# A change to a kernel

A Trainium2 kernel in Tile. Each change is traced through the code before it is run; then its result is given, and at the end why.

## The inputs

From the reference program:

~~~python
kernel_name = 'mk_prb_d2_jaxref_r8_2dc23b'
~~~

The reference program's inputs, by name, type and shape:

~~~text
L0_attn_x: float32 [4, 1024, 128]
L0_attn_Wq: float32 [128, 128]
L0_attn_bq: float32 [128]
L0_attn_Wkv: float32 [16, 128]
L0_attn_bkv: float32 [16]
L0_attn_Wo: float32 [128, 128]
L0_attn_bo: float32 [128]
L0_ffn_q_w: float32 [1024, 128]
L0_ffn_k_w: float32 [1024, 128]
L0_ffn_v_w: float32 [64, 128, 128]
L0_ffn_o_w: float32 [64, 128, 128]
L0_ffn_sel_v_w: float32 [64, 128]
L0_ffn_sel_o_w: float32 [64, 128]
L0_ffn_route_scale: float32 [1]
L1_attn_Wq: float32 [128, 128]
L1_attn_bq: float32 [128]
L1_attn_Wk: float32 [128, 128]
L1_attn_bk: float32 [128]
L1_attn_Wv: float32 [128, 128]
L1_attn_bv: float32 [128]
L1_attn_Wo: float32 [128, 128]
L1_attn_bo: float32 [128]
L1_attn_proj: float32 [16, 64, 8]
L1_ffn_gate_w: float32 [128, 8]
L1_ffn_gate_b: float32 [8]
L1_ffn_w1: float32 [8, 128, 512]
L1_ffn_b1: float32 [8, 512]
L1_ffn_w2: float32 [8, 512, 128]
L1_ffn_b2: float32 [8, 128]
L1_ffn_ws1: float32 [128, 512]
L1_ffn_bs1: float32 [512]
L1_ffn_ws2: float32 [512, 128]
L1_ffn_bs2: float32 [128]
~~~

## The kernel

This version passes the check below. Parts that the changes do not touch are left out, as marked.

~~~python
from contextlib import ExitStack
import concourse.bass as bass
import concourse.tile as tile
from concourse import bass_isa, mybir
from concourse.bass import ds, ts
from concourse.masks import make_identity
from concourse._compat import with_exitstack
F32 = mybir.dt.float32
BF16 = mybir.dt.bfloat16
AF = mybir.ActivationFunctionType
ALU = mybir.AluOpType
AX = mybir.AxisListType
PSUM = bass.MemoryType.PSUM
P = 128
B, T, D = 4, 1024, 128
NT = T // P
EPS_LN = 1e-5
NH, HD = 16, 8
NG = NH // 4
NPART = 3
# ... lines 21 to 27 stand in the diff
FNORM = HD ** -0.25
FRATIO = FJ ** -0.5
EPS_FEAT, EPS_DEN = 1e-4, 1e-2
ME, MH = 8, 512
MHC = MH // P
TC = 512
def bcast(ap, n):
    ap = ap.unsqueeze(len(ap.shape))
    return ap.to_broadcast(list(ap.shape[:-1]) + [n])
@with_exitstack
# ... lines 38 to 49 stand in the diff
    x = [fixed([P, NT, D], f"x{b}") for b in range(B)]
    def load_x(b):
        nc.sync.dma_start(x[b], a["x"][b].rearrange("(n p) d -> p n d", p=P))
    load_x(0)
    ident = fixed([P, P], "ident")
    make_identity(nc, ident)
    identb = const.tile([P, P], BF16, tag="identb", name="identb")
    nc.vector.tensor_copy(identb, ident)
    eps_ln = fixed([P, 1], "eps_ln")
    nc.gpsimd.memset(eps_ln, EPS_LN)
    first = fixed([P, SE], "first")
    for e in range(SE):
        nc.gpsimd.memset(first[:, e : e + 1], float(SE - e))
    sel = fixed([P, 2 * SH * SE], "sel")
    nc.sync.dma_start(sel[:, 0 : SH * SE], a["sel_vT"])
    nc.sync.dma_start(sel[:, SH * SE :], a["sel_oT"])
    rs = fixed([P, 1], "rs")
    nc.sync.dma_start(rs, a["route_scale"].unsqueeze(0).to_broadcast([P, 1]))
    wq0 = fixed([P, D], "wq0")
    nc.sync.dma_start(wq0, a["Wq0T"])
    bq0 = fixed([P, 1], "bq0")
    for g in range(NG):
# ... lines 72 to 74 left out
    wk0 = fixed([P, NSTACK], "wk0")
# ... lines 76 to 80 left out
    bk0 = fixed([NSTACK, 1], "bk0")
    nc.gpsimd.memset(bk0, 1.0)
    keep = fixed([NSTACK, 2], "keep")
    nc.gpsimd.memset(keep, 0.0)
    minus1 = fixed([P, HD], "minus1")
# ... lines 86 to 92 left out
    wv0 = fixed([P, HD], "wv0")
    nc.sync.dma_start(wv0, a["Wkv0T"][:, HD : 2 * HD])
    bv0 = fixed([P, HD], "bv0")
    nc.sync.dma_start(bv0, a["bkv0"][HD : 2 * HD].unsqueeze(0).to_broadcast([P, HD]))
    wo0 = fixed([P, D], "wo0")
    nc.sync.dma_start(wo0, a["Wo0T"])
# ... lines 99 to 105 stand in the diff
            st = pool.tile([P, 6], F32, tag="st", name=f"st{layer}_{b}_{n}", bufs=2)
            nc.vector.bn_stats(st, x[b][:, n, :])
            nc.vector.bn_aggr(mv[:, n, :], st)
            if n % 2:
                yield
        rstd = pool.tile([P, NT], F32, tag="rstd", name=f"rstd{layer}_{b}")
# ... lines 112 to 126 stand in the diff
        def new(n, shape):
            return pool.tile(shape, F32, tag="top_" + n, name=f"{name}_{n}")
        full = [P, groups, SE]
        fb = first.unsqueeze(1).to_broadcast(full)
        for k in range(2):
            m = new(f"m{k}", [P, groups])
            oh = new(f"oh{k}", full) if ohs[k] is None else ohs[k]
            r = new("r", [P, groups])
            nc.vector.tensor_reduce(m, v, axis=AX.X, op=ALU.max)
            nc.vector.tensor_tensor(oh, v, bcast(m, SE), ALU.is_equal)
            nc.vector.tensor_tensor(oh, oh, fb, ALU.mult)
            nc.vector.tensor_reduce(r, oh, axis=AX.X, op=ALU.max)
            nc.vector.tensor_tensor(oh, oh, bcast(r, SE), ALU.is_equal)
            if k == 0:
                nc.vector.scalar_tensor_tensor(v, oh, low, v, ALU.mult, ALU.add)
            found += [m, oh]
            yield
    def weigh(dst, oh0, w0, oh1, w1):
        nc.gpsimd.tensor_tensor(oh0, oh0, bcast(w0, SE), ALU.mult)
# ... lines 146 to 154 stand in the diff
                    nc.tensor.matmul(
                        pl[:, ts(c, P)], lhsT=xnT[b][:, ts(4 * q + c, P)], rhs=sel,
                        start=True, stop=True,
                    )
                pq = pr[:, 4 * q : 4 * q + 4, :].rearrange("p n k -> p (n k)")
                nc.vector.tensor_scalar(pq, pl, -87.0, None, ALU.max)
                nc.scalar.activation(pq, pq, AF.Exp, scale=-1.0)
                nc.vector.tensor_scalar(pq, pq, 1.0, None, ALU.add)
                nc.vector.reciprocal(pq, pq)
                yield
# ... lines 165 to 172 stand in the diff
            den = pre.tile([P, ng], F32, tag="den", name=f"den{b}")
            nc.vector.tensor_tensor(den, m0, m1, ALU.add)
            nc.vector.tensor_scalar(den, den, 1e-9, None, ALU.max)
            nc.vector.reciprocal(den, den)
            nc.vector.tensor_scalar(den, den, rs, None, ALU.mult)
            nc.vector.tensor_tensor(m0, m0, den, ALU.mult)
            nc.vector.tensor_tensor(m1, m1, den, ALU.mult)
            yield
            weigh(to, oh0, m0, oh1, m1)
            nc.gpsimd.tensor_tensor(
# ... lines 183 to 192 stand in the diff
            for c in range(2):
                ps = small(f"q0ps{b}_{c}")
                nc.tensor.matmul(
                    ps, lhsT=wq0, rhs=xnT[b][:, ts(c, 512)], start=True, stop=True
                )
                nc.vector.tensor_scalar(
                    qf[:, ts(c, 512)], ps, bq0, SCALING, ALU.add, ALU.mult
                )
            yield
            qp = at.tile([P, NPART, T], BF16, tag="qp0", name=f"qp0_{b}", bufs=1)
            nc.gpsimd.tensor_copy(qp[:, 0, :], qf)
            for i in range(1, NPART):
                nc.vector.tensor_tensor(qf, qf, qp[:, i - 1, :], ALU.subtract)
                nc.gpsimd.tensor_copy(qp[:, i, :], qf)
# ... lines 207 to 213 stand in the diff
                ps = small(f"k0ps{b}_{c}")
                nc.tensor.matmul(
                    ps[0:NSTACK, :], lhsT=wk0, rhs=xnT[b][:, ts(c, 512)], start=True, stop=True
                )
                nc.vector.tensor_scalar(
                    kf[:, ts(c, 512)], ps[0:NSTACK, :], bk0, None, ALU.add
                )
            yield
            nc.gpsimd.tensor_copy(ks, kf)
            for k in range(NPART - 1):
                nc.vector.scalar_tensor_tensor(
                    kf, ks, keep[:, k : k + 1], kf, ALU.mult, ALU.add
                )
                nc.gpsimd.tensor_copy(ks, kf)
                yield
            va = at.tile([P, NT, 32], F32, tag="va0", name=f"va0_{b}")
            nc.gpsimd.memset(va[:, :, HD + 1 :], 0.0)
            nc.gpsimd.memset(va[:, :, HD : HD + 1], 1.0)
            ps = small(f"v0ps{b}")
            for n in range(NT):
                nc.tensor.matmul(
                    ps[:, ts(n, HD)], lhsT=xnT[b][:, ts(n, P)], rhs=wv0, start=True, stop=True
                )
            nc.vector.tensor_tensor(
                va[:, :, 0:HD], ps[:, 0 : NT * HD].rearrange("p (n d) -> p n d", d=HD),
                bv0.unsqueeze(1).to_broadcast([P, NT, HD]), ALU.add,
# ... lines 240 to 245 stand in the diff
            for i in range(NPART):
                for j in range(NPART):
                    r = 24 * i + HD * j
                    nc.sync.dma_start(
                        qs[r : r + HD],
                        qd[i, ts(g, 4 * HD), :].rearrange("(h d) t -> d h t", d=HD),
                    )
            queries[b, g] = qs
        def mqa_maxima(b, g):
# ... lines 255 to 280 stand in the diff
                for n4 in range(4):
                    nc.tensor.matmul(
                        pt[0 : NPART * 4, ts(n4, P)],
                        lhsT=nmp[:, 4 * c + n4].rearrange("p j i -> p (j i)"),
                        rhs=identb, start=True, stop=True,
                    )
                nc.vector.tensor_copy(nmT[:, ts(c, 512)], pt[0 : NPART * 4, :])
            for j in range(NPART):
                nc.sync.dma_start(qs[NPAIR + j : NPAIR + j + 1], nmT[4 * j : 4 * j + 4, :])
# ... lines 290 to 297 stand in the diff
                        sc = small(f"sT{b}_{g}_{c}_{kt}_{i}")
                        nc.tensor.matmul(
                            sc, lhsT=ks[:, ts(kt, P)], rhs=qs[:, i, ts(c, 512)],
# ... lines 301 to 319 stand in the diff
                pv = pt.rearrange("p (k i s) -> p k i s", i=4, s=32)
                rc = at.tile([P, 4, 4], F32, tag="rc0", name=f"rc0_{b}_{g}_{c}")
                nc.vector.reciprocal(rc, pv[:, :, :, HD])
                for s in range(2):
                    rows = slice(64 * s, 64 * s + 64)
                    to = ob[:, ts(g, 4), ts(c, 8), :].rearrange("u i (k s) d -> u s k i d", s=2)
                    nc.vector.tensor_tensor(
                        to[:, s], pv[rows, :, :, 0:HD], bcast(rc[rows], HD), ALU.mult
# ... lines 328 to 333 stand in the diff
                for k in range(8):
                    nc.tensor.transpose(
                        pt[:, ts(k, 64)], ob[:, 8 * q + k, :, :].rearrange("u h d -> u (h d)"),
                        ident[0:64, 0:64],
                    )
                nc.vector.tensor_copy(
# ... lines 340 to 345 stand in the diff
                for c in range(4):
                    nc.tensor.matmul(
                        po[:, ts(c, P)], lhsT=aTf[:, ts(4 * q + c, P)], rhs=wo0,
                        start=True, stop=True,
# ... lines 350 to 510 stand in the diff
    w1a = {}
    for n in ("Wq1T", "Wk1T", "Wv1T", "Wo1T"):
        w1a[n] = late([P, D], n)
        nc.sync.dma_start(w1a[n], a[n])
# ... lines 515 to 518 left out
    bv1 = late([P, D], "bv1")
    nc.sync.dma_start(bv1, a["bv1"].unsqueeze(0).to_broadcast([P, D]))
    hsum = late([P, NH], "hsum")
    nc.vector.tensor_reduce(
        hsum, ident.rearrange("p (h d) -> p h d", d=HD), axis=AX.X, op=ALU.add
    )
    nc.vector.tensor_scalar(hsum, hsum, 0.5, None, ALU.mult)
# ... lines 526 to 529 left out
    NB = ME + 2
    bias2 = late([NB, D], "bias2")
# ... lines 532 to 534 left out
    comb = late([P, B * NT, NB], "comb")
    w1 = fw.tile([P, ME + 1, MH], F32, tag="w1", name="w1")
    w2 = fw.tile([P, ME + 1, MHC, D], F32, tag="w2", name="w2")
# ... lines 538 to 542 left out
    with tc.tile_pool(name="pre1", bufs=2) as pre:
        for b in range(B):
            for _ in layernorm(1, b, pre):
                pass
        pl = small("router")
        for b in range(B):
            for n in range(NT):
                nc.tensor.matmul(
                    pl[:, ts(b * NT + n, ME)], lhsT=xnT[b][:, ts(n, P)], rhs=gw,
                    start=True, stop=True,
                )
        lg = pre.tile([P, B * NT, ME], F32, tag="lg", name="lg")
        nc.vector.tensor_tensor(
            lg, pl[:, 0 : B * NT * ME].rearrange("p (n e) -> p n e", e=ME),
            gb.unsqueeze(1).to_broadcast([P, B * NT, ME]), ALU.add,
        )
        found = []
        for _ in top_two(pre, lg, B * NT, -1e30, "r", found):
            pass
        m0, oh0, m1, oh1 = found
        ex = pre.tile([P, B * NT], F32, tag="ex", name="ex")
        nc.vector.tensor_tensor(ex, m1, m0, ALU.subtract)
        nc.scalar.activation(ex, ex, AF.Exp)
        nc.vector.tensor_scalar(m0, ex, 1.0, None, ALU.add)
        nc.vector.reciprocal(m0, m0)
        nc.vector.tensor_tensor(m1, ex, m0, ALU.mult)
        weigh(comb[:, :, 0:ME], oh0, m0, oh1, m1)
# ... lines 570 to 577 left out
    with tc.tile_pool(name="fa", bufs=2) as fa:
        bdf = bd.rearrange("p h j -> p (h j)")
        def features(b, n, srcT, sqT, name):
            dd = big(f"dd{name}")
# ... lines 582 to 586 left out
            dps = small(f"dg{name}")
# ... lines 588 to 591 left out
        for b in range(B):
            proj = {}
            for n, wn, bn in (("q", "Wq1T", "bq1"), ("k", "Wk1T", "bk1")):
                dT = fa.tile([P, T], F32, tag=n + "T1", name=f"{n}T1_{b}")
                sq = fa.tile([P, T], F32, tag=n + "sq1", name=f"{n}sq1_{b}")
                for c in range(2):
                    ps = small(f"{n}p1_{b}_{c}")
                    nc.tensor.matmul(
                        ps, lhsT=w1a[wn], rhs=xnT[b][:, ts(c, 512)], start=True, stop=True
                    )
                    nc.vector.tensor_scalar(
                        dT[:, ts(c, 512)], ps, bqk1[bn], FNORM, ALU.add, ALU.mult
                    )
                nc.gpsimd.tensor_tensor(sq, dT, dT, ALU.mult)
                proj[n] = dT, sq
            va = fa.tile([P, NT, NH, HD + 1], F32, tag="va1", name=f"va1_{b}")
            nc.gpsimd.memset(va[:, :, :, HD : HD + 1], 1.0)
            for q in range(2):
                ps = small(f"v1p_{b}_{q}")
                for c in range(4):
                    nc.tensor.matmul(
                        ps[:, ts(c, P)], lhsT=xnT[b][:, ts(4 * q + c, P)], rhs=w1a["Wv1T"],
                        start=True, stop=True,
                    )
                for c in range(4):
                    nc.vector.tensor_tensor(
                        va[:, 4 * q + c, :, 0:HD],
                        ps[:, ts(c, P)].rearrange("p (h d) -> p h d", d=HD),
                        bv1.rearrange("p (h d) -> p h d", d=HD), ALU.add,
                    )
            kf = fa.tile([P, NT, NH, FJ], F32, tag="kf", name=f"kf{b}", bufs=1)
            mk = fa.tile([P, NT, NH], F32, tag="mk", name=f"mk{b}")
            for n in range(NT):
                dd, dps = features(b, n, *proj["k"], f"k{b}_{n}")
                nc.vector.tensor_reduce(mk[:, n, :], dd, axis=AX.X, op=ALU.max)
                dg = fa.tile([P, NH], F32, tag="dgk", name=f"dgk{b}_{n}")
                nc.vector.tensor_copy(dg, dps)
                nc.vector.tensor_tensor(kf[:, n], dd, bcast(dg, FJ), ALU.subtract)
            mx = fa.tile([P, NH], F32, tag="mx", name=f"mx{b}")
            nc.vector.tensor_reduce(mx, mk.rearrange("p n h -> p h n"), axis=AX.X, op=ALU.max)
            stab = fa.tile([P, NH], F32, tag="stab", name=f"stab{b}")
            nc.gpsimd.partition_all_reduce(stab, mx, P, bass_isa.ReduceOp.max)
            for n in range(NT):
                nc.gpsimd.tensor_tensor(kf[:, n], kf[:, n], bcast(stab, FJ), ALU.subtract)
                kn = kf[:, n].rearrange("p h j -> p (h j)")
                nc.scalar.activation(kn, kn, AF.Exp)
                nc.vector.tensor_scalar(kn, kn, FRATIO, EPS_FEAT, ALU.mult, ALU.add)
            kvp = accum(f"kv{b}")
            W = 2 * (HD + 1)
            for pr in range(NH // 2):
                for n in range(NT):
                    nc.tensor.matmul(
                        kvp[:, ts(pr, W)],
                        lhsT=kf[:, n, ts(pr, 2), :].rearrange("p h j -> p (h j)"),
                        rhs=va[:, n, ts(pr, 2), :].rearrange("p h d -> p (h d)"),
# ... lines 647 to 651 left out
            for s in range(2):
                rows = slice(64 * s, 64 * s + 64)
                nc.vector.tensor_copy(kv[rows, :, s, :], kvv[rows, :, s, :])
            oT4 = None
            for n in range(NT):
                dd, dps = features(b, n, *proj["q"], f"q{b}_{n}")
                mq = fa.tile([P, NH], F32, tag="mq", name=f"mq{b}_{n}")
                nc.vector.tensor_reduce(mq, dd, axis=AX.X, op=ALU.max)
                nc.vector.tensor_tensor(mq, mq, dps, ALU.add)
                qf = fa.tile([P, NH, FJ], F32, tag="qf", name=f"qf{b}_{n}")
                nc.vector.tensor_tensor(qf, dd, bcast(mq, FJ), ALU.subtract)
                qff = qf.rearrange("p h j -> p (h j)")
                nc.scalar.activation(qff, qff, AF.Exp)
                nc.vector.tensor_scalar(qff, qff, FRATIO, EPS_FEAT, ALU.mult, ALU.add)
                qfT = fa.tile([P, NH // 2, P], F32, tag="qfT", name=f"qfT{b}_{n}")
                for k4 in range(2):
                    pt = small(f"qfTp{b}_{n}_{k4}")
                    for k in range(4):
                        nc.tensor.transpose(pt[:, ts(k, P)], qff[:, ts(4 * k4 + k, P)], ident)
                    dst = qfT[:, ts(k4, 4), :].rearrange("p k q -> p (k q)")
                    if k4 == 0:
                        nc.vector.tensor_copy(dst, pt)
                    else:
                        nc.scalar.copy(dst, pt)
                op = accum(f"fo{b}_{n}")
                for pr in range(NH // 2):
                    nc.tensor.matmul(
                        op[:, ts(pr, W)], lhsT=qfT[:, pr, :],
                        rhs=kv[:, pr].rearrange("p s d -> p (s d)"), start=True, stop=True,
                    )
                ov = op[:, 0 : NH // 2 * W].rearrange("p (h d) -> p h d", d=HD + 1)
                nr = fa.tile([P, NH], F32, tag="nr", name=f"nr{b}_{n}")
                nc.vector.tensor_scalar(nr, ov[:, :, HD], EPS_DEN, None, ALU.max)
                nc.vector.reciprocal(nr, nr)
                o = fa.tile([P, NH, HD], F32, tag="o1", name=f"o1_{b}_{n}")
                nc.vector.tensor_tensor(o, ov[:, :, 0:HD], bcast(nr, HD), ALU.mult)
                if n % 4 == 0:
                    oT4 = fa.tile([P, 4, P], F32, tag="oT1", name=f"oT1_{b}_{n}")
                pt = small(f"oT1p{b}_{n}")
                nc.tensor.transpose(pt[:, 0:P], o.rearrange("p h d -> p (h d)"), ident)
                nc.scalar.copy(oT4[:, n % 4, :], pt[:, 0:P])
                if n % 4 == 3:
                    pw = small(f"o1w{b}_{n}")
# ... lines 695 to 700 left out
                    nc.vector.tensor_tensor(xs, xs, pw, ALU.add)
    with tc.tile_pool(name="ff", bufs=2) as ff:
        for t in range(B * T // TC):
            b, q = divmod(t, T // TC)
            pc = small(f"cT{t}")
            for c in range(4):
                nc.tensor.matmul(
                    pc[0:NB, ts(c, P)], lhsT=comb[:, 4 * t + c, :], rhs=ident,
                    start=True, stop=True,
                )
            cT = ff.tile([NB, TC], F32, tag="cT", name=f"cTs{t}")
            nc.vector.tensor_copy(cT, pc[0:NB, :])
            for e in range(ME + 1):
                hT = ff.tile([P, MHC, TC], F32, tag="hT", name=f"hT{t}_{e}")
                for c2 in range(MHC // 2):
                    ph = big(f"ph{t}_{e}_{c2}")
                    for j in range(2):
                        c = 2 * c2 + j
                        nc.tensor.matmul(
                            ph[:, ts(j, TC)], lhsT=w1[:, e, ts(c, P)], rhs=xnT[b][:, ts(q, TC)],
                            start=True, stop=True,
                        )
                        nc.scalar.activation(
                            hT[:, c, :], ph[:, ts(j, TC)], AF.Gelu, bias=b1[:, e, c : c + 1]
                        )
                py = accum(f"py{t}_{e}")
                for n in range(4):
                    if e == ME:
                        nc.tensor.matmul(
                            py[:, ts(n, P)], lhsT=cT[:, ts(n, P)], rhs=bias2,
# ... lines 731 to 737 left out
                for n in range(4):
                    xs = x[b][:, 4 * q + n, :]
                    if e < ME:
                        nc.vector.scalar_tensor_tensor(
                            xs, py[:, ts(n, P)], comb[:, 4 * t + n, e : e + 1], xs,
                            ALU.mult, ALU.add,
                        )
                if e == ME:
                    xs = x[b][:, ts(q, 4), :].rearrange("p n d -> p (n d)")
                    nc.vector.tensor_tensor(xs, xs, py, ALU.add)
# ... lines 748 to 750 left out
def _layout(i):
    L0, F0, L1, F1 = "L0_attn_", "L0_ffn_", "L1_attn_", "L1_ffn_"
    return {
        "x": i[L0 + "x"],
        "Wq0T": i[L0 + "Wq"].T,
        "bq0": i[L0 + "bq"].reshape(NG, 4, HD).transpose(1, 2, 0),
        "Wkv0T": i[L0 + "Wkv"].T,
        "bkv0": i[L0 + "bkv"],
        "Wo0T": i[L0 + "Wo"].T,
        "bo0": i[L0 + "bo"],
        "q_wT": i[F0 + "q_w"].T,
        "k_wT": i[F0 + "k_w"].T,
        "v_w": i[F0 + "v_w"],
        "o_w": i[F0 + "o_w"],
        "sel_vT": i[F0 + "sel_v_w"].T,
        "sel_oT": i[F0 + "sel_o_w"].T,
        "route_scale": i[F0 + "route_scale"],
        "Wq1T": i[L1 + "Wq"].T,
        "bq1": i[L1 + "bq"],
        "Wk1T": i[L1 + "Wk"].T,
        "bk1": i[L1 + "bk"],
        "Wv1T": i[L1 + "Wv"].T,
        "bv1": i[L1 + "bv"],
        "Wo1T": i[L1 + "Wo"].T,
# ... lines 775 to 783 left out
        "bs1T": i[F1 + "bs1"].reshape(MHC, P).T,
# ... lines 785 to 804 left out
~~~

## The check

Each version is built for the chip and then run in the instruction-level simulator with its race detector on. The run must end, and the outputs must be finite and agree with the reference within bounds. A version can fail by a data race, a semaphore race, a deadlock, NaN or inf, wrong values, a read of memory that it has not written, or a refusal by the build. The simulator fills memory that was never written with NaN and refuses most reads of bytes that still belong to an earlier tile. Tile gives a tile its slot at its first write; tiles of one tag take their slots in the order in which the code first writes them, while other ready work may be reordered; a deadlock over slots is found when the kernel is built. The race detector takes semaphore waits and drains, with what follows from them, as order. Queue order serves between TensorE's matmuls and transposes, except in the row-tile case below; on another engine it does not order a compute instruction's write after an earlier compute instruction's read, whatever the distance. It also counts as data races, when nothing orders them, two engines on one PSUM bank and 32-partition quadrant, reads included; two matmuls from different row tiles of one tiling mode into one bank and quadrant; and two Pool instructions in which different Q7 cores both read or both write the same 16 partitions, the cores being counted from each operand's start partition. A wait on an engine's compute instruction covers its earlier compute instructions. Most reads of SBUF or PSUM bytes last written under another tensor's name are refused, padding included.

## Change 1, to the kernel above

~~~diff
--- before.py
+++ after.py
@@ -21,7 +21,6 @@
 NPAIR = NPART * NPART * HD
 NSTACK = NPAIR + NPART
 SCALING = HD ** -0.5
-STEPS0 = (NG * B + 1) * 33
 SH, SE = 8, 8
 SSCALE = P ** -0.5
 FJ = 64
@@ -38,12 +37,11 @@
 def two_layers(ctx: ExitStack, tc: tile.TileContext, a: dict, out: bass.AP):
     nc = tc.nc
     const = ctx.enter_context(tc.tile_pool(name="const", bufs=1))
-    psA = ctx.enter_context(tc.tile_pool(name="psA", bufs=2, space=PSUM))
-    psB = ctx.enter_context(tc.tile_pool(name="psB", bufs=4, space=PSUM))
+    psum = {}
     def big(name):
-        return psA.tile([P, 1024], F32, tag="big", name=name)
+        return psum["pairs"].tile([P, 1024], F32, tag="big", name=name)
     def small(name):
-        return psB.tile([P, 512], F32, tag="small", name=name)
+        return psum["banks"].tile([P, 512], F32, tag="small", name=name)
     accum = small
     def fixed(shape, name):
         return const.tile(shape, F32, tag=name, name=name)
@@ -99,7 +97,6 @@
     bo0 = fixed([P, D], "bo0")
     nc.sync.dma_start(bo0, a["bo0"].unsqueeze(0).to_broadcast([P, D]))
     xnT = [fixed([P, T], f"xnT{b}") for b in range(B)]
-    gates = [fixed([P, NT, 2 * SH * SE], f"gates{b}") for b in range(B)]
     def layernorm(layer, b, pool):
         mv = pool.tile([P, NT, 2], F32, tag="mv", name=f"mv{layer}_{b}")
         for n in range(NT):
@@ -112,15 +109,17 @@
         nc.scalar.activation(rstd, mv[:, :, 1], AF.Sqrt, bias=eps_ln)
         nc.vector.reciprocal(rstd, rstd)
         for q in range(NT // 4):
+            xn = pool.tile([P, 4, D], F32, tag="xn", name=f"xn{layer}_{b}_{q}")
+            for c in range(4):
+                n = 4 * q + c
+                nc.vector.tensor_scalar(
+                    xn[:, c, :], x[b][:, n, :], mv[:, n, 0:1], rstd[:, n : n + 1],
+                    ALU.subtract, ALU.mult,
+                )
+            yield
             pt = small(f"lnT{layer}_{b}_{q}")
             for c in range(4):
-                n = 4 * q + c
-                xn = pool.tile([P, D], F32, tag="xn", name=f"xn{layer}_{b}_{n}", bufs=2)
-                nc.vector.tensor_scalar(
-                    xn, x[b][:, n, :], mv[:, n, 0:1], rstd[:, n : n + 1],
-                    ALU.subtract, ALU.mult,
-                )
-                nc.tensor.transpose(pt[:, ts(c, P)], xn, ident)
+                nc.tensor.transpose(pt[:, ts(c, P)], xn[:, c, :], ident)
             nc.scalar.copy(xnT[b][:, ts(q, 512)], pt)
             yield
     def top_two(pool, v, groups, low, name, found, ohs=(None, None)):
@@ -146,9 +145,15 @@
         nc.gpsimd.tensor_tensor(oh1, oh1, bcast(w1, SE), ALU.mult)
         nc.gpsimd.tensor_tensor(dst, oh0, oh1, ALU.add)
     with ExitStack() as l0:
+        psum["banks"] = l0.enter_context(tc.tile_pool(name="ps0", bufs=8, space=PSUM))
         pre = l0.enter_context(tc.tile_pool(name="pre0", bufs=1))
+        wst = l0.enter_context(tc.tile_pool(name="wst", bufs=2))
+        sw = l0.enter_context(tc.tile_pool(name="sw", bufs=2))
+        at = l0.enter_context(tc.tile_pool(name="at", bufs=2))
+        dram = l0.enter_context(tc.tile_pool(name="dram", bufs=2, space=bass.MemoryType.DRAM))
+        l0.enter_context(tc.manual_schedule(engines={mybir.EngineType.PE}))
         def switch_gates(b):
-            pr = pre.tile([P, NT, 2 * SH * SE], F32, tag="pr", name=f"pr{b}")
+            pr = sw.tile([P, NT, 2 * SH * SE], F32, tag="ps", name=f"pr{b}")
             for q in range(NT // 4):
                 pl = small(f"pl{b}_{q}")
                 for c in range(4):
@@ -165,8 +170,9 @@
             ng = NT * 2 * SH
             v = pr.rearrange("p n (g e) -> p (n g) e", e=SE)
             found = []
+            gates[b] = pre.tile([P, NT, 2 * SH * SE], F32, tag="gates", name=f"gates{b}", bufs=2)
             to = gates[b].rearrange("p n (g e) -> p (n g) e", e=SE)
-            oh1 = sw.tile([P, SE, P], F32, tag="gs", name=f"g_oh1{b}")
+            oh1 = sw.tile([P, SE, P], F32, tag="gs", name=f"g_oh1{b}", bufs=3)
             ohs = to, oh1.rearrange("p n (g e) -> p (n g) e", e=SE)
             yield from top_two(pre, v, ng, -4.0, f"g{b}", found, ohs)
             m0, oh0, m1, oh1 = found
@@ -183,10 +189,6 @@
                 x[b], x[b], bo0.unsqueeze(1).to_broadcast([P, NT, D]), ALU.add
             )
             yield
-        wst = l0.enter_context(tc.tile_pool(name="wst", bufs=2))
-        sw = l0.enter_context(tc.tile_pool(name="sw", bufs=2))
-        at = l0.enter_context(tc.tile_pool(name="at", bufs=2))
-        dram = l0.enter_context(tc.tile_pool(name="dram", bufs=2, space=bass.MemoryType.DRAM))
         state, queries = {}, {}
         def mqa_prepare(b):
             qf = at.tile([P, T], F32, tag="f0", name=f"qf0_{b}", bufs=1)
@@ -207,7 +209,6 @@
                 yield
             qd = dram.tile([NPART, P, T], BF16, tag="qd0", name=f"qd0_{b}")
             nc.sync.dma_start(qd.rearrange("i p t -> p i t"), qp)
-            yield
             kf = at.tile([P, T], F32, tag="f0", name=f"kf0_{b}", bufs=1)[0:NSTACK, :]
             ks = at.tile([NSTACK, T], BF16, tag="ks0", name=f"ks0_{b}")
             for c in range(2):
@@ -240,6 +241,8 @@
             )
             ob = at.tile([64, NH, NH, HD], F32, tag="ob0", name=f"ob0_{b}", bufs=1)
             state[b] = qd, ks, va, ob
+            yield
+            mqa_load(b, 0)
         def mqa_load(b, g):
             qd = state[b][0]
             qs = at.tile([NSTACK, 4, T], BF16, tag="qs0", name=f"qs0_{b}_{g}", bufs=3)
@@ -255,26 +258,30 @@
             ks = state[b][1]
             qs = queries[b, g]
             nm = at.tile([P, 4, NT], F32, tag="nm0", name=f"nm0_{b}_{g}")
+            halves = at.tile([P, 4, NT, 2], F32, tag="nmh0", name=f"nmh0_{b}_{g}")
             for n in range(NT):
                 for i in range(4):
-                    sc = big(f"mx{b}_{g}_{n}_{i}")
                     for kc in range(2):
+                        sc = small(f"mx{b}_{g}_{n}_{i}_{kc}")
                         nc.tensor.matmul(
-                            sc[:, ts(kc, 512)],
+                            sc,
                             lhsT=qs[0:NPAIR, i, ts(n, P)],
                             rhs=ks[0:NPAIR, ts(kc, 512)],
                             start=True, stop=True,
                         )
-                    nc.vector.tensor_reduce(
-                        nm[:, i, n : n + 1], sc, axis=AX.X, op=ALU.max, negate=True
-                    )
+                        nc.vector.tensor_reduce(
+                            halves[:, i, n, kc : kc + 1], sc, axis=AX.X, op=ALU.max
+                        )
                     yield
+            nc.vector.tensor_reduce(nm, halves, axis=AX.X, op=ALU.max, negate=True)
             nmp = at.tile([P, NT, NPART, 4], BF16, tag="nmp0", name=f"nmp0_{b}_{g}")
             nmt = nm.rearrange("p i n -> p n i")
             nc.vector.tensor_copy(nmp[:, :, 0, :], nmt)
             for i in range(1, NPART):
                 nc.vector.tensor_tensor(nmt, nmt, nmp[:, :, i - 1, :], ALU.subtract)
                 nc.vector.tensor_copy(nmp[:, :, i, :], nmt)
+            yield
+            yield
             nmT = at.tile([NPART * 4, T], BF16, tag="nmT0", name=f"nmT0_{b}_{g}", bufs=1)
             for c in range(2):
                 pt = small(f"nmT{b}_{g}_{c}")
@@ -290,8 +297,18 @@
         def mqa_values(b, g):
             _, ks, va, ob = state[b]
             qs = queries.pop((b, g))
+            yield
             for c in range(2):
                 ov = accum(f"ov{b}_{g}_{c}")
+                ready = []
+                def weigh_values():
+                    for kt, pTs in ready:
+                        for i, pT in enumerate(pTs):
+                            nc.tensor.matmul(
+                                ov[32 * i : 32 * i + 32, :], lhsT=va[:, kt, :], rhs=pT,
+                                start=(kt == 0), stop=(kt == NT - 1),
+                            )
+                    ready.clear()
                 for kt in range(NT):
                     pTs = []
                     for i in range(4):
@@ -301,19 +318,20 @@
                             start=True, stop=True,
                         )
                         pT = at.tile(
-                            [P, 512], F32, tag="pT0", name=f"pT0_{b}_{g}_{c}_{kt}_{i}", bufs=8
+                            [P, 512], F32, tag="pT0", name=f"pT0_{b}_{g}_{c}_{kt}_{i}", bufs=13
                         )
                         nc.scalar.activation(pT, sc, AF.Exp)
                         pTs.append(pT)
                         if i % 2:
                             yield
-                    for i, pT in enumerate(pTs):
-                        nc.tensor.matmul(
-                            ov[32 * i : 32 * i + 32, :], lhsT=va[:, kt, :], rhs=pT,
-                            start=(kt == 0), stop=(kt == NT - 1),
-                        )
+                    if kt % 2 == 0:
+                        weigh_values()
+                    ready.append((kt, pTs))
+                yield
+                weigh_values()
                 os_ = at.tile([P, 512], F32, tag="os0", name=f"os0_{b}_{g}_{c}", bufs=1)
                 nc.vector.tensor_copy(os_, ov)
+                yield
                 pt = small(f"oT{b}_{g}_{c}")
                 for k in range(4):
                     nc.tensor.transpose(pt[:, ts(k, P)], os_[:, ts(k, P)], ident)
@@ -328,6 +346,7 @@
                     )
         def mqa_out(b):
             ob = state.pop(b)[3]
+            yield
             aT = at.tile([P, 64, NH], F32, tag="f0", name=f"aT0_{b}", bufs=1)
             for q in range(2):
                 pt = small(f"aTp{b}_{q}")
@@ -340,6 +359,7 @@
                     aT[:, :, ts(q, 8)].rearrange("c u h -> c h u"),
                     pt.rearrange("c (h u) -> c h u", u=64),
                 )
+            yield
             aTf = aT.rearrange("c u h -> c (u h)")
             for q in range(2):
                 po = small(f"o0p{b}_{q}")
@@ -350,161 +370,251 @@
                     )
                 xs = x[b][:, ts(q, 4), :].rearrange("p n d -> p (n d)")
                 nc.vector.tensor_tensor(xs, xs, po, ALU.add)
-        def switch_weights(h):
-            qw = wst.tile([P, P], F32, tag="qw", name=f"qw{h}")
-            kw = wst.tile([P, P], F32, tag="kw", name=f"kw{h}")
-            vw = wst.tile([P, SE, P], F32, tag="vw", name=f"vw{h}")
-            ow = wst.tile([P, SE, P], F32, tag="ow", name=f"ow{h}")
-            nc.sync.dma_start(qw, a["q_wT"][:, ts(h, P)])
-            nc.sync.dma_start(kw, a["k_wT"][:, ts(h, P)])
-            nc.sync.dma_start(vw, a["v_w"][ts(h, SE)].rearrange("e d p -> d e p"))
-            nc.sync.dma_start(ow, a["o_w"][ts(h, SE)].rearrange("e p d -> p e d"))
-            return qw, kw, vw, ow
-        def sum_experts(g):
-            nc.gpsimd.tensor_tensor(g[:, 0:4, :], g[:, 0:4, :], g[:, 4:8, :], ALU.add)
-            nc.gpsimd.tensor_tensor(g[:, 0:2, :], g[:, 0:2, :], g[:, 2:4, :], ALU.add)
-        def switch_unit(h, b, w):
-            qw, kw, vw, ow = w
-            qT = sw.tile([P, T], F32, tag="qTs", name=f"qTs{h}_{b}")
-            kT = sw.tile([P, T], F32, tag="kTs", name=f"kTs{h}_{b}")
-            for c in range(2):
-                for w_, dst in ((qw, qT), (kw, kT)):
-                    ps = small(f"qks{h}_{b}_{c}")
-                    nc.tensor.matmul(
-                        ps, lhsT=w_, rhs=xnT[b][:, ts(c, 512)], start=True, stop=True
-                    )
-                    nc.scalar.copy(dst[:, ts(c, 512)], ps)
-            v = sw.tile([P, NT, P], F32, tag="vs", name=f"vs{h}_{b}")
-            vwf = vw.rearrange("d e p -> d (e p)")
-            for n in range(NT):
-                pv = big(f"pv{h}_{b}_{n}")
-                for c in range(2):
-                    nc.tensor.matmul(
-                        pv[:, ts(c, 512)], lhsT=xnT[b][:, ts(n, P)], rhs=vwf[:, ts(c, 512)],
-                        start=True, stop=True,
-                    )
-                g = sw.tile([P, SE, P], F32, tag="gs", name=f"gv{h}_{b}_{n}")
-                nc.vector.tensor_tensor(
-                    g, pv.rearrange("p (e c) -> p e c", e=SE),
-                    bcast(gates[b][:, n, ts(h, SE)], P), ALU.mult,
-                )
-                sum_experts(g)
-                nc.gpsimd.tensor_tensor(v[:, n, :], g[:, 0, :], g[:, 1, :], ALU.add)
                 yield
-            owf = ow.rearrange("p e d -> p (e d)")
-            for qg in range(2):
-                pT = sw.tile([P, NT, 512], F32, tag="pTs", name=f"pTs{h}_{b}_{qg}", bufs=1)
-                go = sw.tile([P, 4, SE], F32, tag="go", name=f"go{h}_{b}_{qg}")
-                for qt in range(4):
-                    n = 4 * qg + qt
-                    sc = big(f"ss{h}_{b}_{n}")
-                    for c in range(2):
-                        nc.tensor.matmul(
-                            sc[:, ts(c, 512)], lhsT=qT[:, ts(n, P)], rhs=kT[:, ts(c, 512)],
-                            start=True, stop=True,
-                        )
-                    nm = sw.tile([P, 1], F32, tag="nms", name=f"nms{h}_{b}_{n}")
-                    nc.vector.tensor_reduce(nm, sc, axis=AX.X, op=ALU.max, negate=True)
-                    nc.vector.tensor_scalar(nm, nm, SSCALE, None, ALU.mult)
-                    p = sw.tile([P, T], F32, tag="ps", name=f"ps{h}_{b}_{n}")
-                    sm = sw.tile([P, 1], F32, tag="sms", name=f"sms{h}_{b}_{n}")
-                    nc.scalar.activation(p, sc, AF.Exp, bias=nm, scale=SSCALE, accum_out=sm)
-                    nc.vector.reciprocal(sm, sm)
-                    nc.vector.tensor_scalar(
-                        go[:, qt, :], gates[b][:, n, ds((SH + h) * SE, SE)], sm, None, ALU.mult
-                    )
-                    for k4 in range(2):
-                        pt = small(f"pTp{h}_{b}_{n}_{k4}")
-                        for k in range(4):
-                            nc.tensor.transpose(pt[:, ts(k, P)], p[:, ts(4 * k4 + k, P)], ident)
-                        dst = pT[:, ts(k4, 4), ts(qt, P)]
-                        src = pt.rearrange("p (k q) -> p k q", k=4)
-                        if k4 == 0:
-                            nc.vector.tensor_copy(dst, src)
-                        else:
-                            nc.scalar.copy(dst, src)
-                    yield
-                cp = accum(f"cp{h}_{b}_{qg}")
-                for kt in range(NT):
-                    nc.tensor.matmul(
-                        cp, lhsT=v[:, kt, :], rhs=pT[:, kt, :],
-                        start=(kt == 0), stop=(kt == NT - 1),
-                    )
-                cT = sw.tile([P, 512], F32, tag="cTs", name=f"cTs{h}_{b}_{qg}")
-                nc.vector.tensor_copy(cT, cp)
-                for qt in range(4):
-                    n = 4 * qg + qt
-                    po = big(f"po{h}_{b}_{n}")
-                    for c in range(2):
-                        nc.tensor.matmul(
-                            po[:, ts(c, 512)], lhsT=cT[:, ts(qt, P)], rhs=owf[:, ts(c, 512)],
-                            start=True, stop=True,
-                        )
-                    g = sw.tile([P, SE, P], F32, tag="gs", name=f"g_o{h}_{b}_{n}")
-                    nc.vector.tensor_tensor(
-                        g, po.rearrange("p (e c) -> p e c", e=SE), bcast(go[:, qt, :], P), ALU.mult
-                    )
-                    sum_experts(g)
-                    nc.gpsimd.tensor_tensor(g[:, 0, :], g[:, 0, :], g[:, 1, :], ALU.add)
-                    nc.gpsimd.tensor_tensor(x[b][:, n, :], x[b][:, n, :], g[:, 0, :], ALU.add)
-                    yield
-        groups = [(b, g) for b in range(B) for g in range(NG)]
         def first_attention():
+            groups = [(b, g) for b in range(B) for g in range(NG)]
             for r in range(len(groups) + 1):
                 sub = []
+                if r > 1 and groups[r - 2][1] == NG - 1:
+                    sub.append(mqa_out(groups[r - 2][0]))
                 if r > 0:
                     sub.append(mqa_values(*groups[r - 1]))
                 if r < len(groups):
                     b, g = groups[r]
-                    if r + 1 < len(groups):
-                        if g == NG - 1:
-                            sub.append(mqa_prepare(b + 1))
-                        else:
-                            mqa_load(b, g + 1)
+                    if g == NG - 1 and b + 1 < B:
+                        while b + 1 not in rows:
+                            yield
+                        sub.append(mqa_prepare(b + 1))
+                    elif g < NG - 1:
+                        mqa_load(b, g + 1)
                     sub.append(mqa_maxima(b, g))
                 while sub:
                     for it in list(sub):
                         if next(it, sub) is sub:
                             sub.remove(it)
-                    yield r
-                if r > 0 and groups[r - 1][1] == NG - 1:
-                    mqa_out(groups[r - 1][0])
-                if r < len(groups) and groups[r][1] == NG - 1 and r + 1 < len(groups):
-                    mqa_load(*groups[r + 1])
-        def second_attention():
-            w = switch_weights(0)
-            for h in range(SH):
-                w_next = switch_weights(h + 1) if h + 1 < SH else None
-                for b in range(B):
-                    for _ in switch_unit(h, b, w):
-                        if h == 0 and b + 1 < B:
-                            next(ahead[b], None)
-                        yield
-                    if h == 0 and b + 1 < B:
-                        for _ in ahead[b]:
-                            pass
-                w = w_next
+                    yield
+            yield from mqa_out(B - 1)
+        gates = {}
+        qkm = pre.tile([P, SH, P], F32, tag="qkm", name="qkm")
+        unit = {}
+        def switch_load(u):
+            b, h = divmod(u, SH)
+            vw = wst.tile([P, SE, P], F32, tag="vw", name=f"vw{u}")
+            ow = wst.tile([P, SE, P], F32, tag="ow", name=f"ow{u}")
+            if b == 0:
+                qk = wst.tile([P, 2, P], F32, tag="qk", name=f"qk{u}")
+                nc.sync.dma_start(qk[:, 0, :], a["q_wT"][:, ts(h, P)])
+                nc.sync.dma_start(qk[:, 1, :], a["k_wT"][:, ts(h, P)])
+                unit[u, "qk"] = qk
+            nc.sync.dma_start(vw, a["v_w"][ts(h, SE)].rearrange("e d p -> d e p"))
+            nc.sync.dma_start(ow, a["o_w"][ts(h, SE)].rearrange("e p d -> p e d"))
+            unit[u, "w"] = vw.rearrange("d e p -> d (e p)"), ow.rearrange("p e d -> p (e d)")
+        def switch_scores(u):
+            if (u, "qk") not in unit:
+                return
+            qk = unit.pop((u, "qk"))
+            pt = small(f"qkT{u}")
+            for j in range(2):
+                nc.tensor.transpose(pt[:, ts(j, P)], qk[:, j, :], ident)
+            qkT = wst.tile([P, 2, P], F32, tag="qkT", name=f"qkT{u}", bufs=1)
+            nc.vector.tensor_copy(qkT.rearrange("p j d -> p (j d)"), pt[:, 0 : 2 * P])
+            yield
+            pa = small(f"qkp{u}")
+            nc.tensor.matmul(
+                pa[:, 0:P], lhsT=qkT[:, 0, :], rhs=qkT[:, 1, :], start=True, stop=True
+            )
+            nc.vector.tensor_scalar(qkm[:, u, :], pa[:, 0:P], SSCALE, None, ALU.mult)
+        def switch_queries(u):
+            b, h = divmod(u, SH)
+            qT = sw.tile([P, T], F32, tag="qTs", name=f"qTs{u}")
+            for c in range(2):
+                ps = small(f"qks{u}_{c}")
+                nc.tensor.matmul(
+                    ps, lhsT=qkm[:, h, :], rhs=xnT[b][:, ts(c, 512)], start=True, stop=True
+                )
+                nc.scalar.copy(qT[:, ts(c, 512)], ps)
+            unit[u, "q"] = qT
+        def add_experts(g):
+            nc.gpsimd.tensor_tensor(g[:, 0:4, :], g[:, 0:4, :], g[:, 4:8, :], ALU.add)
+            nc.gpsimd.tensor_tensor(g[:, 0:2, :], g[:, 0:2, :], g[:, 2:4, :], ALU.add)
+        def switch_values(u, n):
+            b, h = divmod(u, SH)
+            if n == 0:
+                unit[u, "v"] = sw.tile([P, NT, P], F32, tag="vs", name=f"vs{u}")
+            v = unit[u, "v"]
+            g = sw.tile([P, SE, P], F32, tag="gs", name=f"gv{u}_{n}", bufs=3)
+            for c in range(2):
+                pv = small(f"pv{u}_{n}_{c}")
+                nc.tensor.matmul(
+                    pv, lhsT=xnT[b][:, ts(n, P)], rhs=unit[u, "w"][0][:, ts(c, 512)],
+                    start=True, stop=True,
+                )
+                nc.vector.tensor_tensor(
+                    g[:, ts(c, 4), :], pv.rearrange("p (e c) -> p e c", e=4),
+                    bcast(gates[b][:, n, ds(h * SE + 4 * c, 4)], P), ALU.mult,
+                )
+            add_experts(g)
+            nc.gpsimd.tensor_tensor(v[:, n, :], g[:, 0, :], g[:, 1, :], ALU.add)
+        def switch_softmax(u, n):
+            b, h = divmod(u, SH)
+            qT = unit[u, "q"]
+            p = sw.tile([P, T], F32, tag="ps", name=f"ps{u}_{n}")
+            for c in range(2):
+                sc = small(f"ss{u}_{n}_{c}")
+                nc.tensor.matmul(
+                    sc, lhsT=qT[:, ts(n, P)], rhs=xnT[b][:, ts(c, 512)], start=True, stop=True
+                )
+                nc.scalar.copy(p[:, ts(c, 512)], sc)
+            nm = sw.tile([P, 1], F32, tag="nms", name=f"nms{u}_{n}")
+            nc.vector.tensor_reduce(nm, p, axis=AX.X, op=ALU.max, negate=True)
+            sm = sw.tile([P, 1], F32, tag="sms", name=f"sms{u}_{n}", bufs=2 * NT)
+            nc.scalar.activation(p, p, AF.Exp, bias=nm, accum_out=sm)
+            unit[u, "p", n], unit[u, "sum", n] = p, sm
+        def switch_transpose(u, n):
+            qg, qt = divmod(n, 4)
+            if qt == 0:
+                unit[u, "pT", qg] = sw.tile(
+                    [P, NT, 512], F32, tag="pTs", name=f"pTs{u}_{qg}", bufs=1
+                )
+            p, pT = unit.pop((u, "p", n)), unit[u, "pT", qg]
+            for k4 in range(2):
+                pt = small(f"pTp{u}_{n}_{k4}")
+                for k in range(4):
+                    nc.tensor.transpose(pt[:, ts(k, P)], p[:, ts(4 * k4 + k, P)], ident)
+                dst = pT[:, ts(k4, 4), ts(qt, P)]
+                src = pt.rearrange("p (k q) -> p k q", k=4)
+                if k4 == 0:
+                    nc.vector.tensor_copy(dst, src)
+                else:
+                    nc.scalar.copy(dst, src)
+        def switch_context(u, qg):
+            pT, v = unit.pop((u, "pT", qg)), unit[u, "v"]
+            cp = accum(f"cp{u}_{qg}")
+            for kt in range(NT):
+                nc.tensor.matmul(
+                    cp, lhsT=v[:, kt, :], rhs=pT[:, kt, :],
+                    start=(kt == 0), stop=(kt == NT - 1),
+                )
+            cT = sw.tile([P, 512], F32, tag="cTs", name=f"cTs{u}_{qg}")
+            nc.scalar.copy(cT, cp)
+            unit[u, "c", qg] = cT
+        def switch_output(u, n):
+            b, h = divmod(u, SH)
+            qg, qt = divmod(n, 4)
+            cT, sm = unit[u, "c", qg], unit.pop((u, "sum", n))
+            nc.vector.reciprocal(sm, sm)
+            go = sw.tile([P, SE], F32, tag="go", name=f"go{u}_{n}")
+            nc.vector.tensor_scalar(
+                go, gates[b][:, n, ds((SH + h) * SE, SE)], sm, None, ALU.mult
+            )
+            g = sw.tile([P, SE, P], F32, tag="gs", name=f"g_o{u}_{n}", bufs=3)
+            for c in range(2):
+                po = small(f"po{u}_{n}_{c}")
+                nc.tensor.matmul(
+                    po, lhsT=cT[:, ts(qt, P)], rhs=unit[u, "w"][1][:, ts(c, 512)],
+                    start=True, stop=True,
+                )
+                nc.vector.tensor_tensor(
+                    g[:, ts(c, 4), :], po.rearrange("p (e c) -> p e c", e=4),
+                    bcast(go[:, ts(c, 4)], P), ALU.mult,
+                )
+            add_experts(g)
+            nc.gpsimd.tensor_tensor(g[:, 0, :], g[:, 0, :], g[:, 1, :], ALU.add)
+            nc.gpsimd.tensor_tensor(x[b][:, n, :], x[b][:, n, :], g[:, 0, :], ALU.add)
+        U = SH * B
+        weights = (3.2, 2.2, 2.2, 1.8, 3.2, 2.2, 2.2, 1.8)
+        steps0 = (NG * B + 1) * 38
+        PACE = [w * steps0 / ((U - 0.5) * sum(weights)) for w in weights]
+        VALUES = {1: (0,), 2: (1,), 3: (2, 3), 5: (4,), 6: (5,), 7: (6, 7)}
         def run(it):
             for _ in it:
                 pass
         def row_ahead(b):
             yield from layernorm(0, b, pre)
+            rows.add(b)
             yield from switch_gates(b)
+        rows = set()
+        switch_load(0)
         run(layernorm(0, 0, pre))
-        run(mqa_prepare(0))
-        mqa_load(0, 0)
-        run(switch_gates(0))
+        gates_0 = switch_gates(0)
+        run(switch_scores(0))
+        switch_queries(0)
+        prepared = mqa_prepare(0)
+        next(prepared)
         for b in range(1, B):
             load_x(b)
-        ahead = [row_ahead(b) for b in range(1, B)]
         steps = first_attention()
-        done = 0
-        per = STEPS0 / (SH * B * 3 * NT)
-        for k, _ in enumerate(second_attention()):
-            while done < (k + 1) * per and next(steps, None) is not None:
-                done += 1
-        for _ in steps:
-            pass
+        credit = 0.0
+        aside = None
+        for u in range(U + 1):
+            b, h = divmod(u, SH)
+            for n in range(NT):
+                def attend(share):
+                    nonlocal credit
+                    credit += share * PACE[n]
+                    while credit >= 1.0:
+                        credit -= 1.0
+                        if next(steps, steps) is steps:
+                            credit = -1e9
+                if u == 0 and n < 4:
+                    next(gates_0, None)
+                    next(gates_0, None)
+                    next(prepared, None)
+                    next(prepared, None)
+                    if n == 3:
+                        run(gates_0)
+                        run(prepared)
+                if u == 0 and n == 0:
+                    switch_load(1)
+                elif n == 5 and u + 2 < U and u > 0 or u == 0 and n == 7:
+                    switch_load(u + 2 if u else 2)
+                if u < U:
+                    switch_softmax(u, n)
+                if u > 0 or n >= 4:
+                    attend(0.4)
+                if n > 0 and u < U:
+                    switch_transpose(u, n - 1)
+                elif n == 0 and u > 0:
+                    switch_transpose(u - 1, NT - 1)
+                if u > 0 and 1 <= n <= 3:
+                    switch_output(u - 1, n + 3)
+                    if n == 3:
+                        switch_output(u - 1, NT - 1)
+                elif u < U and n >= 5:
+                    switch_output(u, n - 5)
+                    if n == 7:
+                        switch_output(u, 3)
+                if u > 0 or n >= 4:
+                    attend(0.3)
+                if h == SH - 3 and n == 0 and b + 1 < B:
+                    aside = row_ahead(b + 1)
+                if aside is not None and next(aside, aside) is aside:
+                    aside = None
+                if u == 0:
+                    if n == 3:
+                        for i in range(NT):
+                            switch_values(0, i)
+                if u + 1 < U and (u + 1) % SH and n in VALUES:
+                    for i in VALUES[n]:
+                        switch_values(u + 1, i)
+                elif u < U and u > 0 and h == 0 and n < 4:
+                    switch_values(u, 2 * n)
+                    switch_values(u, 2 * n + 1)
+                if n == 4 and u < U:
+                    switch_context(u, 0)
+                elif n == 0 and u > 0:
+                    switch_context(u - 1, 1)
+                if n == 5 and u + 1 < U:
+                    scores = switch_scores(u + 1)
+                if n in (5, 6) and u + 1 < U:
+                    next(scores, None)
+                if n == 7 and u + 1 < U:
+                    switch_queries(u + 1)
+                if u > 0 or n >= 4:
+                    attend(0.3)
+        run(steps)
+    psum["pairs"] = ctx.enter_context(tc.tile_pool(name="psA", bufs=2, space=PSUM))
+    psum["banks"] = ctx.enter_context(tc.tile_pool(name="psB", bufs=4, space=PSUM))
     fw = ctx.enter_context(tc.tile_pool(name="fw", bufs=1))
     def late(shape, name):
         return fw.tile(shape, F32, tag=name, name=name)
~~~

### Trace

1. Hunks in order.
- `STEPS0` goes.
- PSUM pools become a dict: one `ps0` pool of 8 banks in `l0`, then psA (2 x 2 banks) and psB (4 banks) afterwards.
- `gates` moves from four fixed tiles to tag `gates`, bufs=2.
- Layernorm writes `xn` as [P,4,D], yields, then transposes.
- PE is put under `manual_schedule`.
- `pr` moves to tag `ps`, and `gs` gets 3 slots.
- `mqa_prepare` loses a yield and ends with `mqa_load(b, 0)`.
- The maxima use `halves`.
- Values delay their weighing, with `pT0` at 13 slots, and `mqa_out` yields.
- The switch attention is rewritten around `qkm`, per-unit functions and a static loop over u and n.

2. PSUM space. `ps0` takes 8 x 2 KiB = 16 KiB, the whole partition. psA and psB are opened after `with ExitStack() as l0` ends, and take 4 + 4 banks. No `big` call remains inside `l0`, so `psum["pairs"]` is not needed there.

3. SBUF change per partition.
- Growth: `pT0` +10 KiB, `gs` +4, `qkm` +4, `xn` +1, `qkT` +1, `halves` +0.5.
- Shrinkage: `gates` -8, `kTs` -8, `pr` -4.
- The net is near zero.

4. Is the folded score right? `qkT[:,0,:]` is Wq_h as [p,d1] and `qkT[:,1,:]` is Wk_h as [p,d2], so `pa` = sum over p, [d1,d2]. With `lhsT=qkm[:, h, :]` and xnT as rhs, `qT` is [d2,t], and its product with xnT gives the scaled scores. SSCALE is folded in once, and `bias=nm` is the negated row maximum. The algebra holds. For u>=8, `switch_scores` returns early and `qkm[:, h]` is already there.

5. Can `pT0` deadlock under the fixed PE order? At kt=0 `ready` is empty, then [0]; at kt=1 it is [0,1]. At kt=2 four more tiles make 12, then `weigh_values()` frees 8. The last trip leaves kt 6 and 7, eight tiles, weighed after the yield. The peak of 12 is under 13.

6. Tag `ps`, 2 slots, with `pr` holding one. `p(n)` waits for the transposes of `p(n-1)`. On PE the score matmuls of n come first; they need only two PSUM banks, and the transposes follow without needing `p(n)`. No cycle. The slots of `pTs` (1) close too: context 0 is at n=4 and the first write of the second half at n=5; context 1 is at n=0 of the next unit and its successor at n=1. `vs(u+2)` starts at n=1 of u+1, after `switch_context(u,1)` at n=0.

7. Attention buffers. `qs0` has three live: values r-1, maxima r, load r+1. `f0` is used by prepare(b+1) in round 4b+3 and by `mqa_out(b)` in round 4b+5. `ob0` has one slot; `mqa_out(b)` reads it in its first steps, while values(b+1,0) first writes it after eight kt trips. `rows` receives b+1 from the row ahead, so the waiting loop ends.

8. Rows ahead for b>=1. `aside` starts at h=5, n=0 and gets one step per n. Layernorm has 4 + 4 yields, gates 2 + 2 + 1 + 1, so 14 steps, ending near h=6, n=6. `switch_queries` for the next row is at h=7, n=7, and its values come at h=0. These gates are final before they are read.

9. Row 0 is different. Are its gates final before their first read? Generator `gates_0` yields as follows:
- once after each q (calls 1, 2);
- in `top_two` once after k=0 and once after k=1 (calls 3, 4);
- after the `den` work (call 5);
- after `weigh(to, oh0, m0, oh1, m1)` and the bo0 add (call 6).

The loop calls `next(gates_0, None)` twice for each n below 4. No earlier line advances it. So n=0 performs calls 1 and 2, n=1 calls 3 and 4, n=2 calls 5 and 6. The weighted gates exist only from n=2.

10. Who reads before that? At u=0 the explicit block delays `switch_values(0, i)` to n=3, which is safe. The following line is separate: `if u + 1 < U and (u + 1) % SH and n in VALUES`. For u=0 this is 1 < 32, 1 % 8 = 1, and `VALUES = {1: (0,), ...}`. So at n=1 `switch_values(1, 0)` is emitted. It reads `gates[b][:, n, ds(h * SE + 4 * c, 4)]` with b=0, n=0, h=1.

11. What do those bytes hold? Call 3 created `gates[0]` and used it as `ohs[0]`; its last write so far is `nc.vector.tensor_tensor(oh, oh, bcast(r, SE), ALU.is_equal)`. The tile is written, so there is no NaN, but it holds a one-hot of the top expert: 1.0 there, and 0 for the second. The right values are m0·rs/(m0+m1) and m1·rs/(m0+m1). Tile orders the read after that write and before `weigh`, since dependencies follow the traced order. The stale value is therefore deterministic and no race is reported.

12. Is it rewritten later? `switch_values(1, 1)` at n=2 reads final gates; `VALUES` covers tile 0 only at n=1, so `v[:, 0, :]` of unit 1 is never recomputed. Both `switch_context(1, 0)` and `(1, 1)` use it with kt=0. Thus 128 of 1024 keys in head 1 of batch 0 have wrong values, touching all 1024 output rows of that batch. The size depends on the weights and `route_scale`; those and the bounds are not printed, so a tolerated error remains possible.

13. Other accesses: `sms` has 16 slots against at most 6 live in traced order. `ow(u+2)` waits for output(u,7) at n=3 of the next unit, and other ready loads may go ahead of it. `gs` with `oh1` held leaves two slots. Pool reads only SBUF.

14. Weighing: builder, slots, banks and races show no fault. The one definite fault is the unweighted gate read by `switch_values(1, 0)` at u=0, n=1, the same on every schedule. The forecast is finite wrong values, with the doubt lying in whether one value tile exceeds the bounds.

Verdict before the run: it gives wrong values (chance of passing: 27 in 100).

### Result

The version read memory that it had not written, or went out of bounds.

~~~text
RuntimeError: Attempt to read data for sbuf tensor vs8_5773 (id: 778) accessed memory that's potentially conflicting with
  - vs6_3702 (line 443, id: 496)
~~~

## Trying a fix

The message says that a read of `vs8_5773` (id 778) met bytes still belonging to `vs6_3702` (line 443, id 496), the earlier user of its slot. Unit 8 has b=1, h=0. At n=0 `n in VALUES` is false, so the `elif` writes value tiles 0 and 1. At n=1, 2 and 3 the first condition holds, since 9 % 8 is 1, and it serves unit 9; the `elif` that should write tiles 2 to 7 of unit 8 is skipped. `switch_context(8, 0)` at n=4 reads all eight. Units 16 and 24 repeat this. A repair can let both branches run: the added `elif` becomes `if`. Steps 9 to 12 found a separate early gate read; a third `next(gates_0, None)` per n completes all six calls by n=1, before `switch_values(1, 0)`.

~~~diff
--- before.py
+++ after.py
@@ -560,4 +560,5 @@
                     next(gates_0, None)
                     next(gates_0, None)
+                    next(gates_0, None)
                     next(prepared, None)
                     next(prepared, None)
@@ -598,5 +599,5 @@
                     for i in VALUES[n]:
                         switch_values(u + 1, i)
-                elif u < U and u > 0 and h == 0 and n < 4:
+                if u < U and u > 0 and h == 0 and n < 4:
                     switch_values(u, 2 * n)
                     switch_values(u, 2 * n + 1)
~~~

All eight tiles of units 8, 16 and 24 are written by n=3, before the context at n=4. `vs9` starts at n=1, after `switch_context(7, 1)`, so two slots suffice, and `vw8` ends its use before the load at n=5. The extra gate calls carry no TensorE work, so that order stays. Added value matmuls take further `gs` slots and PSUM banks in turn without a visible cycle. The remaining doubt is a fault after unit 8, which the stopped run never reached. Chance of passing: 80 in 100.

The patched version passed the check.

The run confirms that the patched version passes the whole check, units after 8 included; it was not run on a chip. Changing `elif` to `if` cures the fault and adds no ordering construct. The third `next(gates_0, None)` was not tested alone. It gives up some of the spreading of row 0's gate work; deferring `switch_values(1, 0)` to n=2 of u=0, ahead of `switch_values(1, 1)`, would be another place to mend that read.

## Why change 1 failed

The check's rule decides: most reads of bytes last written under another tensor's name are refused, and this one was. Before the change, `switch_unit` filled `v` in one `for n in range(NT)` loop ahead of its first reader, so no branch could leave a tile out.

By the code, a chip would multiply six tiles of batch 0's head 6 values into batch 1's context: wrong numbers (not run).

The trace in hindsight. Step 8 is wrong: "its values come at h=0". It assumed that the `elif` runs for n=0 to 3, and the companion `if` was evaluated only for u=0, in step 10. Step 6 likewise placed the first write of `vs(u+2)` at n=1 of u+1, untrue for unit 8, whose first write is at n=0 of u=8, and never counted the tiles written.

Steps 9 to 12, recounted, hold: `switch_values(1, 0)` at u=0, n=1 reads one-hot gates before `weigh`. The patched version removes that read together with the other fault, so the runs do not show whether its error would exceed the bounds. Step 14 was wrong to call that read the one definite fault: the six unwritten tiles of `vs8` were a definite fault too, and the one that stopped the run.

To carry over. When a hand-written static schedule fills one unit's buffer in an `if` and another unit's in its `elif`, evaluate both conditions at each boundary unit for every n, and count the tiles written before the first reader of the whole buffer.
